# A change to a kernel

A Trainium2 kernel in raw Bass. Each change is traced through the code before it is run; then its result is given, and at the end why.

## The inputs

From the reference program:

~~~python
kernel_name = 'mk_gnn_preln_d4_gnn_r32_c52d49'
~~~

The reference program's inputs, by name, type and shape:

~~~text
x: float32 [3125, 64]
src: int32 [53125]
dst: int32 [53125]
edge_attr_64: float32 [53125, 64]
edge_attr_8: float32 [53125, 8]
edge_type_64: int32 [53125]
edge_weight: float32 [53125]
L0_gnn_relation_emb: float32 [64, 64]
L0_gnn_W: float32 [128, 64]
L1_gnn_Wk1: float32 [64, 64]
L1_gnn_Wk2: float32 [64, 64]
L1_gnn_Wk3: float32 [64, 576]
L1_gnn_Wv1: float32 [64, 64]
L1_gnn_Wv2: float32 [64, 64]
L1_gnn_Wv3: float32 [64, 576]
L1_gnn_W_logit: float32 [128, 4]
L1_gnn_W_out: float32 [576, 64]
L2_gnn_W1: float32 [64, 64]
L2_gnn_b1: float32 [64]
L2_gnn_gamma: float32 [64]
L2_gnn_beta: float32 [64]
L2_gnn_W2: float32 [64, 64]
L2_gnn_b2: float32 [64]
L3_gnn_W_self: float32 [64, 64]
L3_gnn_b_self: float32 [64]
L3_gnn_W_neigh: float32 [64, 64]
L3_gnn_b_neigh: float32 [64]
L3_gnn_W_var: float32 [64, 64]
L3_gnn_b_var: float32 [64]
~~~

## The kernel

This version passes the check below. Parts that the changes do not touch are left out, as marked.

~~~python
import concourse.bass as bass
from concourse import mybir
from contextlib import ExitStack
F32 = mybir.dt.float32
I32 = mybir.dt.int32
BF16 = mybir.dt.bfloat16
ALU = mybir.AluOpType
ACT = mybir.ActivationFunctionType
AX = mybir.AxisListType
ds = bass.ds
PE, DVE, ACTIVATION, SP = (mybir.EngineType.PE, mybir.EngineType.DVE, mybir.EngineType.Activation,
                           mybir.EngineType.SP)
N, E, D = 3125, 53125, 64
P = 128
BLOCKS = -(-N // P)
NP = BLOCKS * P
TILES = -(-E // P)
STEPS = TILES + BLOCKS - 1
U = 4
GROUPS = STEPS // U
RING = 2
ITERS = GROUPS // RING
TGROUPS = TILES // U
TITERS = TGROUPS // RING
TPAD = TILES + RING * U
Q = 110
W = 4 * P
EPAD = E + P + 123
NONE = 16384
BIG = 1.0e30
AGG = 72
BANK = 512
# ... lines 33 to 37 left out
        self.sb, self.pb, self.sem, self.a, self.out, self.ctx = sb, pb, sem, a, out, ctx
# ... lines 39 to 42 left out
    def __init__(self, eng, sem, base=0):
        self.eng, self.sem, self.base, self.n = eng, sem, base, 0
# ... lines 45 to 48 left out
    def link(self, ins):
        self.inc(ins)
        self.eng.wait_ge(self.sem, self.base + self.n)
def apart(eng, sem):
    eng.sem_inc(sem, 1)
def bc(ap, shape):
    return ap.broadcast_to(shape)
def some(nc, engine, row, at, n, max_val):
    return nc.values_load_multi_w_load_instructions(row[0:1, ds(at, n)], engines=[engine], min_val=0,
                                                    max_val=max_val)[1]
def blocks_at(nc, engine, blk, g, groups=1):
    return some(nc, engine, blk[:, 0, :], g * U, U * groups, BLOCKS - 1)
def columns_at(nc, engine, blk, g, groups=1):
    return some(nc, engine, blk[:, 1, :], g * U, U * groups, 4 * BANK - AGG)
def program(nc, a, out):
    with ExitStack() as ctx:
        def sb(name, shape, dt=F32, stack=ctx):
            return stack.enter_context(nc.sbuf_tensor(name, shape, dt))
        def pb(name, shape, stack):
            return stack.enter_context(nc.psum_tensor(name, shape, F32))
        used = []
        def sem(name):
            used.append(nc.alloc_semaphore(name))
            return used[-1]
# ... lines 73 to 78 left out
        c.s_apart = nc.alloc_semaphore("apart")
        c.iota = sb("iota", [P, P])
        c.iota_p = sb("iota_p", [P, 1])
        c.ident = sb("ident", [P, P])
# ... lines 83 to 87 left out
        c.penD = sb("penD", [Q, W + 1])
        c.penS = sb("penS", [Q, W + 1])
        c.edge0 = sb("edge0", [1, STEPS + U], I32)
        c.deg = sb("deg", [P, BLOCKS])
        c.tick = sb("tick", [P, 1])
        rows = nc.dram_tensor("rows", (NP, D), F32, kind="Internal").ap()
        c.rows_flat, c.rows = rows, rows.rearrange("(b p) d -> p b d", p=P)
# ... lines 95 to 99 left out
        c.loc_dram = nc.dram_tensor("loc_dram", ((STEPS + U) * P,), F32, kind="Internal").ap()
# ... lines 101 to 109 left out
def layernorm_relu(v, V, act_root, x, h, t):
# ... lines 111 to 115 left out
    v.link(V.tensor_reduce(t.s[:], t.w[:], AX.X, ALU.add))
# ... lines 117 to 120 left out
def blocks_of(ps, width):
    for j in range(4):
# ... lines 123 to 133 stand in the diff
        rrow = sb(name + "rrow", [1, 2, Q], F32, st)
        erow = sb(name + "erow", [1, 2, Q], F32, st)
        carry = sb(name + "carry", [1, 2, Q + 2], F32, st)
        ccol = sb(name + "ccol", [Q, 2], F32, st)
        ps_x = pb(name + "ps_x", [Q, W], st)
        ps_r = pb(name + "ps_r", [1, 2, Q], st)
        ps_e = pb(name + "ps_e", [1, 2, Q], st)
        ps_c = pb(name + "ps_c", [Q, 2], st)
        ps_b = pb(name + "ps_b", [P, 4, Q], st)
# ... lines 143 to 153 stand in the diff
            v.link(V.memset(carry[:], -BIG))
            V.tensor_copy(ccol[:], runs[:]).then_inc(s_run, 1)
# ... lines 156 to 165 stand in the diff
                v.link(V.tensor_tensor_scan(carry[:, 0, 1:Q + 1], rrow[:, 0, :], erow[:, 0, :], -BIG, ALU.add, ALU.max))
                v.link(V.tensor_tensor_scan(carry[:, 1, 1:Q + 1][:, ::-1], rrow[:, 1, :][:, ::-1],
                                            erow[:, 1, :][:, ::-1], -BIG, ALU.add, ALU.max))
# ... lines 169 to 179 stand in the diff
        @block.scalar
# ... lines 181 to 187 stand in the diff
            pe.wait_ge(s_run, 1)
            for o in range(2):
# ... lines 190 to 198 stand in the diff
                pe.wait_ge(s_cr, n + 1)
                T.transpose(ps_c[:, 0:1], carry[:, 0, 0:Q], c.ident[0:1, 0:1])
# ... lines 201 to 207 stand in the diff
    sb, sem = c.sb, c.sem
    loc, blk = (c.locD, c.blkD) if order == "dst" else (c.locS, c.blkS)
    with st:
        H = [sb(f"{name}H{h}", [P, U, P], F32, st) for h in range(RING)]
# ... lines 212 to 214 left out
        block = st.enter_context(nc.Block(name))
        @block.vector
        def _(dve):
            V = nc.vector
            with dve.Fori(0, ITERS) as i:
                for h in range(RING):
                    at = (i * RING + h) * U
                    dve.wait_ge(s_used, i * RING + h + 1)
                    V.tensor_tensor(H[h][:], bc(c.iota[:, None, :], [P, U, P]),
                                    bc(loc[:, ds(at, U)].unsqueeze(2), [P, U, P]), ALU.is_equal).then_inc(s_y, 1)
# ... lines 225 to 227 left out
        def _(act):
            with act.Fori(0, ITERS) as i:
                for h in range(RING):
                    at = (i * RING + h) * U
                    act.wait_ge(s_used, i * RING + h + 1)
                    apart(act, c.s_apart)
                    nc.scalar.copy(Y[h][:, :, D:D + 1], EX[:, ds(at, U), :]).then_inc(s_e, 1)
                    if squares:
                        nc.scalar.activation(Y2[h][:], G[:, ds(at, U), :], ACT.Square).then_inc(s_e, 1)
# ... lines 237 to 256 left out
def layer0(nc, c):
    sb, pb, sem, a = c.sb, c.pb, c.sem, c.a
    st = ExitStack()
    full = [P, BLOCKS, D]
    with st:
        G = sb("l0G", [P, STEPS, D], F32, st)
        L = sb("l0L", [P, STEPS, 1], F32, st)
# ... lines 264 to 274 left out
            def _(sp):
                sp.dma_start(WT[:], a["l0_WT"]).then_inc(s_w, 16)
                sp.dma_start(relT[:], a["l0_relT"]).then_inc(s_w, 16)
# ... lines 278 to 290 left out
            def _(act):
                act.wait_ge(s_q, 1)
                nc.scalar.activation(t.s[:], t.s[:], ACT.Sqrt).then_inc(s_r, 1)
            @block.tensor
            def _(pe):
                pe.wait_ge(s_w, 32)
                nc.tensor.matmul(ps_rw[:, 0:D], WT[:, 0:D], relT[:], start=True, stop=True)
                nc.tensor.matmul(ps_rw[:, D:2 * D], WT[:, D:2 * D], relT[:], start=True, stop=True).then_inc(s_rw, 1)
# ... lines 299 to 329 left out
                    def _(act):
                        act.wait_ge(s_q, 1)
                        nc.scalar.activation(t.s[:], t.s[:], ACT.Sqrt).then_inc(s_r, 1)
def layer0_tables(nc, c, name, emb, T1, RW):
    sb, pb, sem = c.sb, c.pb, c.sem
    with ExitStack() as st:
        rows = sb(name + "rows", [P, BLOCKS, 2 * D], F32, st)
# ... lines 337 to 339 left out
        s_t = sem(name + "t"); s_c = sem(name + "c"); s_m = sem(name + "m"); s_v = sem(name + "v"); s_o = sem(name + "o")
        groups = [(b, min(4, BLOCKS - b)) for b in range(0, BLOCKS, 4)]
        block = st.enter_context(nc.Block(name))
# ... lines 343 to 358 left out
        def _(act):
            for j, (b, n) in enumerate(groups):
                act.wait_ge(s_t, j + 1)
                if j >= 2:
                    act.wait_ge(s_m, j - 1)
                nc.scalar.copy(eT[j % 2][:, 0:n * P], ps_t[j % 2][:, 0:n * P]).then_inc(s_c, 1)
        @block.vector
        def _(dve):
            V = nc.vector
            v = Chain(dve, s_v)
            v.link(V.tensor_copy(rows[:, :, 0:D], emb[:]))
            for j, (b, n) in enumerate(groups):
                dve.wait_ge(s_m, j + 1)
                m = ps_m[j % 2][:, 0:n * P].rearrange("p (b f) -> p b f", f=P)
                v.link(V.tensor_copy(T1[:, b:b + n, :], m[:, :, 0:D]))
                v.link(V.tensor_copy(rows[:, b:b + n, D:], m[:, :, D:]))
        @block.sync
        def _(sp):
            sp.wait_ge(s_v, 1 + 2 * len(groups))
            sp.dma_start(c.table.rearrange("(b p) f -> p b f", p=P), rows[:]).then_inc(s_o, 16)
            sp.wait_ge(s_o, 16)
def layer0_logits(nc, c, name, G, L, T1, typ):
    sb, pb, sem = c.sb, c.pb, c.sem
    with ExitStack() as st:
        R = [sb(f"{name}R{h}", [P, U, 2 * D], F32, st) for h in range(RING)]
        H = [sb(f"{name}H{h}", [P, U, P], F32, st) for h in range(RING)]
        HT = [sb(f"{name}HT{h}", [P, W], F32, st) for h in range(RING)]
# ... lines 386 to 389 left out
        ps_h = [pb(f"{name}ps_h{h}", [P, W], st) for h in range(RING)]
        ps_s = [pb(f"{name}ps_s{h}", [P, BANK], st)[:, 0:U * D].rearrange("p (u d) -> p u d", u=U) for h in range(RING)]
        s_idx = sem(name + "idx"); s_g = [sem(f"{name}g{h}") for h in range(RING)]
        s_h = sem(name + "h"); s_t = sem(name + "t"); s_tc = sem(name + "tc"); s_s = sem(name + "s")
        s_used = sem(name + "used"); s_keep = sem(name + "keep"); s_v = sem(name + "v")
        block = st.enter_context(nc.Block(name))
        @block.gpsimd
        def _(pool):
            with pool.Fori(0, ITERS) as i:
                for h in range(RING):
                    pool.wait_ge(s_idx, i * RING + h + 1)
                    apart(pool, c.s_apart)
                    for k in range(U):
                        nc.gpsimd.indirect_dma_start(
                            out=R[h][:, k, :], out_offset=None, in_=c.table,
                            in_offset=bass.IndirectOffsetOnAxis(ap=idx[h][:, k:k + 1], axis=0)).then_inc(s_g[h], 16)
# ... lines 406 to 464 left out
    sb, pb, sem = c.sb, c.pb, c.sem
# ... lines 466 to 470 left out
        s_t = sem(name + "t"); s_c = sem(name + "c"); s_m = sem(name + "m"); s_v = sem(name + "v")
        groups = [(b, min(4, BLOCKS - b)) for b in range(0, BLOCKS, 4)]
        block = st.enter_context(nc.Block(name))
# ... lines 474 to 493 left out
        def _(act):
            q = 0
            for j, (b, n) in enumerate(groups):
                if j >= 2:
                    act.wait_ge(s_m, j - 1)
                for i in range(n_t):
                    act.wait_ge(s_t, q + 1)
                    nc.scalar.copy(eT[j % 2][:, i, 0:n * P], ps_t[q % 2][:, 0:n * P]).then_inc(s_c, 1)
                    q += 1
# ... lines 503 to 517 left out
    sem = c.sem
# ... lines 519 to 532 left out
        def _(act):
            act.wait_ge(s_q, 1)
            nc.scalar.activation(t.s[:], t.s[:], ACT.Sqrt).then_inc(s_r, 1)
        @block.sync
        def _(sp):
            sp.wait_ge(s_h, 1)
            sp.dma_start(c.rows, h[:]).then_inc(s_o, 16)
            sp.wait_ge(s_o, 16)
def layer2(nc, c):
    sb, sem, a = c.sb, c.sem, c.a
    full = [P, BLOCKS, D]
    st = ExitStack()
    with st:
        src = sb("l2src", [P, STEPS + U], I32, st)
# ... lines 547 to 556 left out
        s_in = sem("l2_in"); s_v = sem("l2_v"); s_q = sem("l2_q"); s_r = sem("l2_r")
        with nc.Block("l2_start") as block:
            @block.sync
            def _(sp):
                sp.dma_start(src[:], c.src_dram).then_inc(s_in, 16)
                sp.dma_start(val[:].rearrange("p s f -> p (s f)"), c.val_dram).then_inc(s_in, 16)
                for i in range(2):
                    sp.dma_start(Wt[i][:], a[f"l2_W{i + 1}"]).then_inc(s_in, 16)
                for i, k in enumerate(("l2_b1", "l2_gamma", "l2_beta", "l2_b2")):
                    sp.dma_start(row[:, i, :], a[k].partition_broadcast(P)).then_inc(s_in, 16)
                sp.wait_ge(s_in, 16 * 8)
# ... lines 568 to 579 left out
            def _(act):
                act.wait_ge(s_q, 1)
                nc.scalar.activation(t.s[:], t.s[:], ACT.Sqrt).then_inc(s_r, 1)
        norm_and_table(nc, c, "l2n", h, t, scale=dinv)
        for conv in range(2):
# ... lines 585 to 590 left out
                    def _(dve):
                        V = nc.vector
                        v = Chain(dve, s_v)
                        for b, view in blocks_of(ps, D):
                            v.link(V.tensor_tensor(y[:, b, :], view, h[:, b, :], ALU.add))
                        v.link(V.tensor_tensor(y[:], y[:], bc(dinv[:].unsqueeze(2), full), ALU.mult))
# ... lines 597 to 601 left out
            s_h = sem("l2b_h"); s_o = sem("l2b_o")
# ... lines 603 to 626 left out
                def _(act):
                    act.wait_ge(s_q, 1)
                    nc.scalar.activation(mean[:], mean[:], ACT.Sqrt).then_inc(s_r, 1)
                @block.tensor
                def _(pe):
                    for j in range(2):
                        pe.wait_ge(s_s, j + 1)
                        nc.tensor.matmul(ps[:, j, :], c.ones[:], sums[:], start=True, stop=True).then_inc(s_m, 1)
                @block.sync
                def _(sp):
                    sp.wait_ge(s_h, 1)
                    sp.dma_start(c.rows, h[:]).then_inc(s_o, 16)
                    sp.wait_ge(s_o, 16)
def gathered_sums(nc, c, name, src, val, ps):
    sb, sem = c.sb, c.sem
    with ExitStack() as st:
        R = [sb(f"{name}R{h}", [P, U, D], F32, st) for h in range(RING)]
        H = [sb(f"{name}H{h}", [P, U, P], F32, st) for h in range(RING)]
# ... lines 645 to 648 left out
        block = st.enter_context(nc.Block(name))
        @block.gpsimd
        def _(pool):
            gather(nc, c, pool, c.rows_flat, R, idx, s_idx, s_g)
        @block.scalar
        def _(act):
            with act.Fori(0, ITERS) as i:
                for h in range(RING):
                    g = i * RING + h
                    act.wait_ge(s_taken, g + 1)
                    apart(act, c.s_apart)
                    nc.scalar.copy(idx[h][:], src[:, ds(g * U, U)]).then_inc(s_idx, 1)
# ... lines 661 to 699 left out
def layer3(nc, c):
    sb, sem, a = c.sb, c.sem, c.a
    full = [P, BLOCKS, D]
    st = ExitStack()
    with st:
        src = sb("l3src", [P, STEPS + U], I32, st)
        h = sb("l3h", full, F32, st)
        G = sb("l3G", [P, STEPS, D], F32, st)
        L = sb("l3L", [P, STEPS, 1], F32, st)
# ... lines 709 to 713 left out
        s_in = sem("l3_in"); s_v = sem("l3_v")
        with nc.Block("l3_start") as block:
            @block.sync
            def _(sp):
                sp.dma_start(src[:], c.src_dram).then_inc(s_in, 16)
                for i, k in enumerate(("self", "neigh", "var")):
                    sp.dma_start(Wt[i][:], a[f"l3_WT_{k}"]).then_inc(s_in, 16)
                    sp.dma_start(row[:, i, :], a[f"l3_b_{k}"].partition_broadcast(P)).then_inc(s_in, 16)
                sp.wait_ge(s_in, 16 * 7)
            @block.vector
            def _(dve):
                v = Chain(dve, s_v)
                dve.wait_ge(s_in, 16 * 7)
                for i in (1, 2):
                    v.link(nc.vector.tensor_tensor(row[:, 0, :], row[:, 0, :], row[:, i, :], ALU.add))
# ... lines 729 to 734 left out
                def _(dve):
                    v = Chain(dve, s_v)
                    for b, view in blocks_of(ps, D + 1):
                        v.link(nc.vector.tensor_copy(mean[:, b, :], view))
# ... lines 739 to 763 left out
def layer3_logits(nc, c, src, x, G, L, ps):
    sb, pb, sem = c.sb, c.pb, c.sem
    name = "l3a"
    with ExitStack() as st:
# ... lines 768 to 786 stand in the diff
            def indices(g, h):
                act.wait_ge(s_used, g + 1)
                act.wait_ge(s_keep, g + 1)
# ... lines 790 to 806 stand in the diff
        @block.vector
        def _(dve):
            V = nc.vector
# ... lines 810 to 818 stand in the diff
                    g = i * RING + h
                    dve.wait_ge(s_sum, g + RING)
# ... lines 821 to 826 stand in the diff
                    v.link(V.tensor_reduce(e[:], S[:], AX.X, ALU.add))
                    v.link(V.tensor_scalar(L[:, ds(g * U, U), 0], e[:], D ** -0.5, None, ALU.mult))
        @block.tensor
        def _(pe):
            T = nc.tensor
            for j in range(4):
                T.matmul(ps[:, j * BANK:(j + 1) * BANK], c.zeros[:, 0:P], c.zeros[:], start=True, stop=True)
            pe.wait_ge(s_one, RING)
# ... lines 835 to 845 stand in the diff
                                    .rearrange("p a d -> p (a d)"), start=True, stop=True)
                last.then_inc(s_q, 1)
            dst_rows(0, 0)
            with pe.Fori(0, ITERS) as i:
                for h in range(RING):
# ... lines 851 to 856 stand in the diff
                                        skip_group_check=True)
                    last.then_inc(s_sum, 1)
HEADS = 4
HEAD_D = [(max(0, (F1 // HEADS * n - D) // 8), (F1 // HEADS * (n + 1) - D) // 8) for n in range(HEADS)]
OUTER = 8 * D
def layer1(nc, c):
# ... lines 863 to 868 stand in the diff
        src = sb("l1src", [P, STEPS + U], I32, st)
        val = sb("l1val", [P, STEPS, 9], F32, st)
        L = sb("l1L", [P, STEPS, HEADS], F32, st)
        WE = sb("l1WE", [P, STEPS, HEADS + 1], F32, st)
        W1 = sb("l1W1", [D, P], F32, st)
        W2 = sb("l1W2", [P, P], F32, st)
        K3, V3 = (sb(f"l1{k}", [D, F1], F32, st) for k in ("K3", "V3"))
        Wl = sb("l1Wl", [P, HEADS], F32, st)
        s_in = sem("l1_in"); s_w2 = sem("l1_w2")
        with nc.Block("l1_start") as block:
            @block.sync
            def _(sp):
                sp.dma_start(src[:], c.src_dram).then_inc(s_in, 16)
                sp.dma_start(val[:].rearrange("p s f -> p (s f)"), c.val_dram).then_inc(s_in, 16)
                sp.wait_ge(s_w2, 1)
                for t_, k in ((W1[:, 0:D], "Wk1"), (W2[0:D, 0:D], "Wk2"), (K3[:], "Wk3"), (W1[:, D:P], "Wv1"),
                              (W2[D:P, D:P], "Wv2"), (V3[:], "Wv3"), (Wl[:], "W_logit")):
                    sp.dma_start(t_, a["l1_" + k]).then_inc(s_in, 16)
                sp.wait_ge(s_in, 16 * 9)
            @block.vector
            def _(dve):
                nc.vector.memset(W2[:], 0.0).then_inc(s_w2, 1)
        with ExitStack() as keys:
            h = sb("l1h", full, F32, keys)
            sh2 = sb("l1sh2", [P, STEPS, 8], F32, keys)
            t = Scratch(s=sb("l1s", [P, BLOCKS], F32, keys), w=sb("l1w", full, F32, keys))
            norm_and_table(nc, c, "l1n", h, t)
            with nc.Block("l1_squares") as block:
# ... lines 897 to 904 stand in the diff
            def _(dve):
                V = nc.vector
                v = Chain(dve, s_v)
                v.link(V.tensor_tensor(WE[:, :, 0:HEADS], L[:], bc(val[:, :, 0:1], [P, STEPS, HEADS]), ALU.mult))
                v.link(V.tensor_copy(WE[:, :, HEADS:HEADS + 1], val[:, :, 0:1]))
                v.link(V.tensor_scalar(pos[:], WE[:, :, 0:HEADS], 0.0, None, ALU.is_gt))
                V.tensor_scalar(L[:], WE[:, :, 0:HEADS], 1e-34, None, ALU.max).then_inc(s_q, 1)
                dve.wait_ge(s_r, 1)
                v.link(V.tensor_tensor(L[:], L[:], pos[:], ALU.mult))
            @block.scalar
            def _(act):
                act.wait_ge(s_q, 1)
                nc.scalar.activation(L[:], L[:], ACT.Sqrt).then_inc(s_r, 1)
# ... lines 918 to 924 stand in the diff
        R = [sb(f"{name}R{h}", [P, U, D], F32, st) for h in range(RING)]
        loc = [sb(f"{name}loc{h}", [P, W], F32, st) for h in range(RING)]
        HT = [sb(f"{name}HT{h}", [P, W], F32, st) for h in range(RING)]
# ... lines 928 to 932 left out
        m = [sb(f"{name}m{j}", [P, D, 8], F32, st) for j in range(2)]
# ... lines 934 to 945 stand in the diff
        s_h = sem(name + "h"); s_q = sem(name + "q")
        s_z = sem(name + "z"); s_m1 = sem(name + "m1"); s_m2 = sem(name + "m2"); s_a1 = sem(name + "a1")
# ... lines 948 to 954 stand in the diff
            Gp = nc.gpsimd
            def onehot(g, h, loads):
                pool.wait_ge(s_loc[h], loads * 16)
                apart(pool, c.s_apart)
                Gp.tensor_scalar(HT[h][:], loc[h][:], c.iota_p[:, 0:1], None, ALU.is_equal).then_inc(s_h, 1)
            def rows(g, h):
                pool.wait_ge(s_idx, g + 1)
                apart(pool, c.s_apart)
# ... lines 963 to 966 left out
            def groups(i):
                for h in range(RING):
                    g = i * RING + h
                    if not (isinstance(i, int) and h == 0):
                        pool.wait_ge(s_q, g)
                    onehot(g + 1, (h + 1) % RING, i + 1 + (h + 1) // RING)
                    rows(g + 1, (h + 1) % RING)
                    if not isinstance(i, int):
                        pool.wait_ge(s_st, g - 1)
# ... lines 976 to 981 left out
            with pool.Fori(1, ITERS) as i:
                groups(i)
            pool.wait_ge(s_g[0], (ITERS + 1) * (16 * U))
        @block.sync
        def _(sp):
            def edges(g, h):
                sp.wait_ge(s_m1, g + 1)
                e0 = some(nc, SP, c.edge0, g * U, U, E)
                for k in range(U):
# ... lines 991 to 998 stand in the diff
                    sp.wait_ge(s_g[h], (i + 1) * (16 * U))
                    sp.dma_start(G[:, ds(g * (U * D), U * D)], R[h][:].rearrange("p u d -> p (u d)")
# ... lines 1001 to 1007 stand in the diff
            sp.wait_ge(s_loc[0], 16 * (ITERS + 1))
        @block.scalar
        def _(act):
            A = nc.scalar
            def groups(i):
                for h in range(RING):
                    g = i * RING + h
                    start = isinstance(i, int) and h == 0
                    act.wait_ge(s_z, g + RING)
                    if not start:
                        act.wait_ge(s_G[(h + 1) % RING], (i + h) * 16)
                    apart(act, c.s_apart)
                    A.copy(idx[(h + 1) % RING][:], src[:, ds((g + 1) * U, U)]).then_inc(s_idx, 1)
                    act.wait_ge(s_m1, g + RING + 2)
                    A.activation(g1[:], ps_m[:], ACT.Gelu_apprx_tanh).then_inc(s_a1, 1)
                    if not start:
                        act.wait_ge(s_st, g)
                        A.copy(scT[:], ps_s[:]).then_inc(s_stc, 1)
                        act.wait_ge(s_hid[(h + 1) % RING], (i + h) * 16)
# ... lines 1027 to 1048 stand in the diff
                    dve.wait_ge(s_q, g + 1)
# ... lines 1050 to 1055 stand in the diff
                    V.tensor_tensor(scal[h][:, :, 0:D], z[h][:], ps_0, ALU.mult).then_inc(s_scal0, 1)
                    for k in range(U + 1):
                        s = g * U + k
                        if k < U:
                            dve.wait_ge(s_k, s + 1)
                            if not (isinstance(i, int) and h == 0 and k < 2):
                                dve.wait_ge(s_v, s - 1)
                            V.tensor_tensor(m[k % 2][:], ps_d[k % 2][:].rearrange("p (d s) -> p d s", s=8),
                                            bc(sh2[:, ds(s, 1), :], [P, D, 8]), ALU.mult).then_inc(s_d, 1)
# ... lines 1065 to 1078 stand in the diff
            def first_layer(h, loads):
                pe.wait_ge(s_ea[h], loads * (16 * U))
                T.matmul(ps_m[:], W1[:], ea[h][:], start=True, stop=True).then_inc(s_m1, 1)
            def second_layer(g):
                pe.wait_ge(s_a1, g + 1)
                T.matmul(ps_m[:], W2[:], g1[:], start=True, stop=True).then_inc(s_m2, 1)
            def dst_rows(g, h):
                blk = blocks_at(nc, PE, c.blkD, g)
                pe.wait_ge(s_h, g + RING + 1)
# ... lines 1088 to 1091 left out
                last.then_inc(s_q, 1)
# ... lines 1093 to 1099 left out
            def channels(s, k, h):
                pe.wait_ge(s_d, s + 1)
                T.matmul(ps_d[k % 2][:], g2[h][0:D, k * P:(k + 1) * P], K3[:, D:F1], start=True, stop=True
                         ).then_inc(s_k, 1)
            def turn(g, h):
                pe.wait_ge(s_scal, g + 1)
# ... lines 1106 to 1118 stand in the diff
                    after_first = not (isinstance(i, int) and h == 0)
                    hn = (h + 1) % RING
# ... lines 1121 to 1125 left out
                    second_layer(g + 1)
                    channels(g * U + 2, 2, h)
# ... lines 1128 to 1134 stand in the diff
            first_layer(0, 1)
            second_layer(0)
            dst_rows(0, 0)
            plain_channels(0, 0, False)
            groups(0)
# ... lines 1140 to 1146 stand in the diff
    M = D + HEADS + 1
    with ExitStack() as st:
        R = [sb(f"{name}R{h}", [P, U, D], F32, st) for h in range(RING)]
        H = [sb(f"{name}H{h}", [P, U, P], F32, st) for h in range(RING)]
# ... lines 1151 to 1161 left out
        s_h = sem(name + "h"); s_hu = sem(name + "hu"); s_k = sem(name + "k"); s_0 = sem(name + "0"); s_v = sem(name + "v")
        s_y0 = sem(name + "y0"); s_d = sem(name + "d"); s_seg = sem(name + "seg")
        s_acc = sem(name + "acc"); s_x = sem(name + "x"); s_z = sem(name + "z"); s_xs = sem(name + "xs")
        block = st.enter_context(nc.Block(name))
        @block.gpsimd
        def _(pool):
            pool.sem_inc(s_x, RING)
            with pool.Fori(0, ITERS) as i:
                for h in range(RING):
# ... lines 1171 to 1174 left out
                    for n, (d0, d1) in enumerate(HEAD_D):
                        nc.gpsimd.tensor_tensor(xa[h][:, :, d0:d1], R[h][:, :, d0:d1],
                                                bc(A[:, ds(at, U), n:n + 1], [P, U, d1 - d0]), ALU.mult).then_inc(s_v, 1)
                    nc.gpsimd.tensor_tensor(x0[h][:], R[h][:], bc(A[:, ds(at, U), 0:1], [P, U, D]),
                                            ALU.mult).then_inc(s_x, 1)
# ... lines 1180 to 1187 left out
        def _(sp):
            with sp.Fori(0, ITERS) as i:
                for h in range(RING):
                    g = i * RING + h
                    sp.wait_ge(s_hu, g + 1)
                    sp.dma_start(g2[h][:], hidden[:, ds(g * W, W)]).then_inc(s_g2[h], 16)
                    sp.wait_ge(s_x, g + 1)
                    sp.dma_start(R[h][:].rearrange("p u d -> p (u d)"), G[:, ds(g * (U * D), U * D)]
                                 ).then_inc(s_R[h], 16)
        @block.vector
        def _(dve):
# ... lines 1199 to 1206 left out
            def groups(i):
# ... lines 1208 to 1237 left out
        def _(pe):
# ... lines 1239 to 1244 left out
            def groups(i):
# ... lines 1246 to 1270 left out
def layer1_output(nc, c, acc):
    sb, pb, sem, a = c.sb, c.pb, c.sem, c.a
    name = "l1o"
    Z = OUTER + D
    with ExitStack() as st:
# ... lines 1276 to 1282 left out
        s_in = sem(name + "in"); s_v = sem(name + "v"); s_q = sem(name + "q"); s_r = sem(name + "r")
        s_s = sem(name + "s"); s_t = sem(name + "t"); s_c = sem(name + "c"); s_o = sem(name + "o")
        s_x = sem(name + "x")
        block = st.enter_context(nc.Block(name))
        @block.sync
        def _(sp):
            sp.dma_start(Wo[:, 0:4, :], a["l1_W_out"][D:F1, :].rearrange("(c p) o -> p c o", p=P)).then_inc(s_in, 16)
            sp.dma_start(Wo[0:D, 4, :], a["l1_W_out"][0:D, :]).then_inc(s_in, 16)
# ... lines 1291 to 1338 left out
        def _(sp):
            sp.dma_start(c.out.rearrange("(b p) d -> p b d", p=P), c.x[:]).then_inc(s_out, 16)
            sp.wait_ge(s_out, 16)
def prepare(nc, c):
    st, banks = ExitStack(), ExitStack()
    sb, pb, sem, a = c.sb, c.pb, c.sem, c.a
    NB = BLOCKS
    with st:
        recD = sb("recD", [P, STEPS + U, 4], I32, st)
        frecD = sb("frecD", [P, STEPS, 9], F32, st)
# ... lines 1349 to 1366 left out
        before = sb("before", [P, P], F32, st)
        after = sb("after", [P, P], F32, st)
# ... lines 1369 to 1372 left out
        HT = [sb(f"HT{h}", [P, W], F32, st) for h in range(RING)]
# ... lines 1374 to 1392 left out
        s_in = sem("p_in"); s_fill = sem("p_fill"); s_fill0 = sem("p_fill0")
        s_v = sem("p_v"); s_cntp = sem("p_cntp"); s_cnt = sem("p_cnt"); s_off = sem("p_off")
        s_rec = sem("p_rec"); s_frec = sem("p_frec")
# ... lines 1396 to 1398 left out
        s_selr = sem("p_sel_ready"); s_idx = sem("p_idx"); s_vl = sem("p_vl"); s_ht = sem("p_turned_onehots")
# ... lines 1400 to 1402 left out
        block = banks.enter_context(nc.Block("prepare"))
        @block.sync
        def _(sp):
            sp.dma_start(srcI[:], a["edges_by_partition"]).then_inc(s_in, 16)
            sp.dma_start(dstI[:], a["dst_by_partition"]).then_inc(s_in, 16)
            sp.dma_start(c.x[:], a["x"].rearrange("(b p) d -> p b d", p=P)).then_inc(s_in, 16)
            sp.wait_ge(s_fill0, 2)
# ... lines 1410 to 1420 stand in the diff
                             ).then_inc(s_row[h], 16)
            for h in range(RING):
# ... lines 1423 to 1458 left out
        def _(act):
            act.wait_ge(s_off, 1)
            with act.Fori(0, GROUPS) as g:
                e0 = some(nc, ACTIVATION, c.edge0, g * U, U, E)
                for k in range(U):
# ... lines 1464 to 1473 stand in the diff
            V = nc.vector
            v.link(V.memset(c.recS[:], 0))
# ... lines 1476 to 1481 left out
            dve.wait_ge(s_in, 48)
            dve.wait_ge(s_const, CONSTS)
            src = srcI[:, :, 0]
# ... lines 1485 to 1553 left out
            def turned_onehot(h, n):
                dve.wait_ge(s_vl, n)
                V.tensor_scalar(HT[h][:], low[:], c.iota_p[:, 0:1], None, ALU.is_equal).then_inc(s_ht, 1)
# ... lines 1557 to 1663 left out
    st = ExitStack()
    sb, pb, sem = c.sb, c.pb, c.sem
# ... lines 1666 to 1675 left out
        s_loc = sem("k_loc"); s_lt = sem("k_loc_turned"); s_ltc = sem("k_loc_copied")
        s_out = sem("k_out"); s_srcc = sem("k_srcs"); s_rs = sem("k_records"); s_v = sem("k_v"); s_key = sem("k_key"); s_t = sem("k_turned")
        s_c = sem("k_copied"); s_prev = sem("k_prev"); s_pen = sem("k_pen"); s_nxt = sem("k_next")
        block = st.enter_context(nc.Block("slots"))
# ... lines 1680 to 1691 left out
        def _(act):
            act.wait_ge(s_lt, 1)
            nc.scalar.copy(LT[:], ps_loc[:]).then_inc(s_ltc, 1)
# ... lines 1695 to 1739 left out
    src, dst, typ = (np.asarray(inputs[k]) for k in ("src", "dst", "edge_type_64"))
# ... lines 1741 to 1769 left out
~~~

## The check

Each version is built for the chip and then run in the instruction-level simulator with its race detector on. The run must end, and the outputs must be finite and agree with the reference within bounds. A version can fail by a data race, a semaphore race, a deadlock, NaN or inf, wrong values, a read of memory that it has not written, or a refusal by the build. The simulator fills memory that was never written with NaN and refuses most reads of bytes that still belong to an earlier tile. The race detector takes semaphore waits and drains, with what follows from them, as order. Queue order serves between TensorE's matmuls and transposes, except in the row-tile case below; on another engine it does not order a compute instruction's write after an earlier compute instruction's read, whatever the distance. It also counts as data races, when nothing orders them, two engines on one PSUM bank and 32-partition quadrant, reads included; two matmuls from different row tiles of one tiling mode into one bank and quadrant; and two Pool instructions in which different Q7 cores both read or both write the same 16 partitions, the cores being counted from each operand's start partition. A wait on an engine's compute instruction covers its earlier compute instructions. Most reads of SBUF or PSUM bytes last written under another tensor's name are refused, padding included.

## Change 1, to the kernel above

~~~diff
--- before.py
+++ after.py
@@ -123,11 +123,11 @@
         n = min(7, BLOCKS - 7 * j)
         yield (slice(7 * j, 7 * j + n),
                ps[:, j * BANK:j * BANK + n * AGG].rearrange("p (b f) -> p b f", f=AGG)[:, :, 0:width])
-def segment_exp(nc, c, name, L, pen, heads):
+def segment_exp(nc, c, name, L, pen, heads, rows=None):
     st = ExitStack()
     sb, pb, sem = c.sb, c.pb, c.sem
     with st:
-        X = sb(name + "X", [Q, W], F32, st)
+        X = sb(name + "X", [Q, heads, W], F32, st)
         F = sb(name + "F", [Q, W], F32, st)
         B = sb(name + "B", [Q, W], F32, st)
         runs = sb(name + "runs", [Q, 2], F32, st)
@@ -143,11 +143,17 @@
         s_v = sem(name + "v"); s_run = sem(name + "run"); s_rr = sem(name + "rr")
         s_x = sem(name + "x"); s_e = sem(name + "e"); s_er = sem(name + "er"); s_cr = sem(name + "cr")
         s_cc = sem(name + "cc"); s_m = sem(name + "m"); s_ex = sem(name + "ex"); s_b = sem(name + "b")
-        s_done = sem(name + "done")
+        s_done = sem(name + "done"); s_in = sem(name + "in")
         block = st.enter_context(nc.Block(name))
+        if rows is not None:
+            @block.sync
+            def _(sp):
+                sp.dma_start(X[:], rows).then_inc(s_in, 16)
         @block.vector
         def _(dve):
             V = nc.vector
+            if rows is not None:
+                dve.wait_ge(s_in, 16)
             v = Chain(dve, s_v)
             v.link(V.tensor_reduce(runs[:, 0:1], pen[:, 0:W], AX.X, ALU.min))
             v.link(V.tensor_reduce(runs[:, 1:2], pen[:, 1:W + 1], AX.X, ALU.min))
@@ -156,10 +162,12 @@
             dve.wait_ge(s_rr, 1)
             v.link(V.tensor_copy(rrow[:], ps_r[:]))
             for n in range(heads):
-                dve.wait_ge(s_x, n + 1)
-                v.link(V.tensor_copy(X[:], ps_x[:]))
-                v.link(V.tensor_tensor_scan(F[:], pen[:, 0:W], X[:], -BIG, ALU.add, ALU.max))
-                v.link(V.tensor_tensor_scan(B[:, ::-1], pen[:, 1:W + 1][:, ::-1], X[:, ::-1], -BIG, ALU.add, ALU.max))
+                x = X[:, n, :]
+                if rows is None:
+                    dve.wait_ge(s_x, n + 1)
+                    v.link(V.tensor_copy(x, ps_x[:]))
+                v.link(V.tensor_tensor_scan(F[:], pen[:, 0:W], x, -BIG, ALU.add, ALU.max))
+                v.link(V.tensor_tensor_scan(B[:, ::-1], pen[:, 1:W + 1][:, ::-1], x[:, ::-1], -BIG, ALU.add, ALU.max))
                 dve.sem_inc(s_e, 1)
                 dve.wait_ge(s_er, n + 1)
                 v.link(V.tensor_copy(erow[:], ps_e[:]))
@@ -169,11 +177,11 @@
                 dve.sem_inc(s_cr, 1)
                 dve.wait_ge(s_cc, n + 1)
                 v.link(V.tensor_copy(ccol[:], ps_c[:]))
-                v.link(V.tensor_tensor_scan(F[:], pen[:, 0:W], X[:], ccol[:, 0:1], ALU.add, ALU.max))
-                v.link(V.tensor_tensor_scan(B[:, ::-1], pen[:, 1:W + 1][:, ::-1], X[:, ::-1], ccol[:, 1:2],
+                v.link(V.tensor_tensor_scan(F[:], pen[:, 0:W], x, ccol[:, 0:1], ALU.add, ALU.max))
+                v.link(V.tensor_tensor_scan(B[:, ::-1], pen[:, 1:W + 1][:, ::-1], x[:, ::-1], ccol[:, 1:2],
                                             ALU.add, ALU.max))
                 v.link(V.tensor_tensor(F[:], F[:], B[:], ALU.max))
-                V.tensor_tensor(X[:], X[:], F[:], ALU.subtract).then_inc(s_m, 1)
+                V.tensor_tensor(x, x, F[:], ALU.subtract).then_inc(s_m, 1)
                 dve.wait_ge(s_b, n + 1)
                 V.tensor_copy(L[:, 0:STEPS, n].rearrange("p (q j) -> p j q", j=4), ps_b[:]).then_inc(s_done, 1)
                 dve.wait_ge(s_done, n + 1)
@@ -181,7 +189,7 @@
         def _(act):
             for n in range(heads):
                 act.wait_ge(s_m, n + 1)
-                nc.scalar.activation(X[:], X[:], ACT.Exp).then_inc(s_ex, 1)
+                nc.scalar.activation(X[:, n, :], X[:, n, :], ACT.Exp).then_inc(s_ex, 1)
         @block.tensor
         def _(pe):
             T = nc.tensor
@@ -190,9 +198,10 @@
                 last = T.transpose(ps_r[:, o, :], runs[:, o:o + 1], c.ident[0:Q, 0:Q])
             last.then_inc(s_rr, 1)
             for n in range(heads):
-                for j in range(4):
-                    last = T.transpose(ps_x[:, j * P:(j + 1) * P], L[:, j:STEPS:4, n], c.ident[:])
-                last.then_inc(s_x, 1)
+                if rows is None:
+                    for j in range(4):
+                        last = T.transpose(ps_x[:, j * P:(j + 1) * P], L[:, j:STEPS:4, n], c.ident[:])
+                    last.then_inc(s_x, 1)
                 pe.wait_ge(s_e, n + 1)
                 T.transpose(ps_e[:, 0, :], F[:, W - 1:W], c.ident[0:Q, 0:Q])
                 T.transpose(ps_e[:, 1, :], B[:, 0:1], c.ident[0:Q, 0:Q]).then_inc(s_er, 1)
@@ -201,7 +210,7 @@
                 T.transpose(ps_c[:, 1:2], carry[:, 1, 2:Q + 2], c.ident[0:1, 0:1]).then_inc(s_cc, 1)
                 pe.wait_ge(s_ex, n + 1)
                 for j in range(4):
-                    last = T.transpose(ps_b[:, j, :], X[:, j * P:(j + 1) * P], c.ident[0:Q, 0:Q])
+                    last = T.transpose(ps_b[:, j, :], X[:, n, j * P:(j + 1) * P], c.ident[0:Q, 0:Q])
                 last.then_inc(s_b, 1)
 def weighted_sums(nc, c, name, order, G, EX, ps, squares=False):
     st = ExitStack()
@@ -768,19 +777,30 @@
         R = [sb(f"{name}R{h}", [P, U, D + 1], F32, st) for h in range(RING)]
         H = [sb(f"{name}H{h}", [P, U, P], F32, st) for h in range(RING)]
         HT = [sb(f"{name}HT{h}", [P, W], F32, st) for h in range(RING)]
+        loc = [sb(f"{name}loc{h}", [P, W], F32, st) for h in range(RING)]
         idx = [sb(f"{name}idx{h}", [P, U], I32, st) for h in range(RING)]
         S = sb(name + "S", [P, U, D], F32, st)
         e = sb(name + "e", [P, U], F32, st)
-        ps_h = [pb(f"{name}ps_h{h}", [P, W], st) for h in range(RING)]
         ps_q = [pb(f"{name}ps_q{h}", [P, BANK], st)[:, 0:U * D].rearrange("p (u d) -> p u d", u=U) for h in range(RING)]
         s_idx = sem(name + "idx"); s_g = [sem(f"{name}g{h}") for h in range(RING)]
-        s_h = sem(name + "h"); s_t = sem(name + "t"); s_tc = sem(name + "tc"); s_q = sem(name + "q")
+        s_loc = [sem(f"{name}loc{h}") for h in range(RING)]
+        s_h = sem(name + "h"); s_ht = sem(name + "ht"); s_q = sem(name + "q")
         s_used = sem(name + "used"); s_keep = sem(name + "keep"); s_v = sem(name + "v"); s_sum = sem(name + "sum")
         s_one = sem(name + "one")
         block = st.enter_context(nc.Block(name))
         @block.gpsimd
         def _(pool):
             gather(nc, c, pool, c.rows_flat, R, idx, s_idx, s_g)
+        @block.sync
+        def _(sp):
+            def node_rows(g, h):
+                sp.wait_ge(s_ht, g + 1)
+                sp.dma_start(loc[h][:], c.loc_dram[ds(g * W, W)].partition_broadcast(P)).then_inc(s_loc[h], 16)
+            node_rows(0, 0)
+            with sp.Fori(0, ITERS) as i:
+                for h in range(RING):
+                    node_rows(i * RING + (h + 1), (h + 1) % RING)
+            sp.wait_ge(s_loc[0], 16 * (ITERS + 1))
         @block.scalar
         def _(act):
             A = nc.scalar
@@ -790,17 +810,12 @@
                 act.wait_ge(s_sum, g + 1)
                 apart(act, c.s_apart)
                 A.copy(idx[h][:], src[:, ds(g * U, U)]).then_inc(s_idx, 1)
-            def turned(g, h):
-                act.wait_ge(s_t, g + 1)
-                A.copy(HT[h][:], ps_h[h][:]).then_inc(s_tc, 1)
             act.sem_inc(s_keep, RING)
             indices(0, 0)
-            turned(0, 0)
             with act.Fori(0, ITERS) as i:
                 for h in range(RING):
                     g = i * RING + h
                     indices(g + 1, (h + 1) % RING)
-                    turned(g + 1, (h + 1) % RING)
                     act.wait_ge(s_g[h], (i + 1) * (16 * U))
                     apart(act, c.s_apart)
                     A.copy(G[:, ds(g * U, U), :], R[h][:, :, 0:D]).then_inc(s_keep, 1)
@@ -810,9 +825,14 @@
             def onehot(g, h):
                 V.tensor_tensor(H[h][:], bc(c.iota[:, None, :], [P, U, P]),
                                 bc(c.locD[:, ds(g * U, U)].unsqueeze(2), [P, U, P]), ALU.is_equal).then_inc(s_h, 1)
+            def turned_onehot(h, loads):
+                dve.wait_ge(s_loc[h], loads * 16)
+                V.tensor_scalar(HT[h][:], loc[h][:], c.iota_p[:, 0:1], None, ALU.is_equal).then_inc(s_ht, 1)
             for h in range(RING):
                 V.memset(R[h][:, :, D:D + 1], 1.0).then_inc(s_one, 1)
             dve.sem_inc(s_used, RING)
+            dve.sem_inc(s_ht, RING)
+            turned_onehot(0, 1)
             onehot(0, 0)
             with dve.Fori(0, ITERS) as i:
                 for h in range(RING):
@@ -821,6 +841,7 @@
                     onehot(g + 1, (h + 1) % RING)
                     v = Chain(dve, s_v, g * 2)
                     dve.wait_ge(s_q, g + 1)
+                    turned_onehot((h + 1) % RING, i + 1 + (h + 1) // RING)
                     dve.wait_ge(s_g[h], (i + 1) * (16 * U))
                     V.tensor_tensor(S[:], ps_q[h], R[h][:, :, 0:D], ALU.mult).then_inc(s_used, 1)
                     dve.wait_ge(s_used, g + RING + 1)
@@ -835,11 +856,7 @@
             pe.sem_inc(s_sum, RING)
             def dst_rows(g, h):
                 blk = blocks_at(nc, PE, c.blkD, g)
-                pe.wait_ge(s_h, g + 1)
-                for k in range(U):
-                    last = T.transpose(ps_h[h][:, k * P:(k + 1) * P], H[h][:, k, :], c.ident[:])
-                last.then_inc(s_t, 1)
-                pe.wait_ge(s_tc, g + 1)
+                pe.wait_ge(s_ht, g + RING + 1)
                 pe.wait_ge(s_used, g + 1)
                 for k in range(U):
                     last = T.matmul(ps_q[h][:, k, :], HT[h][:, k * P:(k + 1) * P], x[:, ds(blk[k], 1), :]
@@ -851,6 +868,7 @@
                     g = i * RING + h
                     dst_rows(g + 1, (h + 1) % RING)
                     cols = columns_at(nc, PE, c.blkD, g)
+                    pe.wait_ge(s_h, g + 1)
                     pe.wait_ge(s_g[h], (i + 1) * (16 * U))
                     for k in range(U):
                         last = T.matmul(ps[:, ds(cols[k], D + 1)], H[h][:, k, :], R[h][:, k, :], start=False, stop=True,
@@ -863,6 +881,7 @@
     sb, sem, a = c.sb, c.sem, c.a
     full = [P, BLOCKS, D]
     G = nc.dram_tensor("l1_G", (P, STEPS * D), F32, kind="Internal").ap()
+    logits = nc.dram_tensor("l1_logits", (HEADS, Q * W), F32, kind="Internal").ap()
     hidden = nc.dram_tensor("l1_hidden", (D, STEPS * P), F32, kind="Internal").ap()
     st = ExitStack()
     with st:
@@ -897,8 +916,8 @@
                 @block.vector
                 def _(dve):
                     nc.vector.tensor_tensor(sh2[:], val[:, :, 1:9], val[:, :, 1:9], ALU.mult)
-            layer1_logits(nc, c, src, h, sh2, L, G, hidden, W1, W2, K3, Wl)
-        segment_exp(nc, c, "l1e", L, c.penD, HEADS)
+            layer1_logits(nc, c, src, h, sh2, logits, G, hidden, W1, W2, K3, Wl)
+        segment_exp(nc, c, "l1e", L, c.penD, HEADS, logits.rearrange("n (q f) -> q n f", q=Q))
         s_v = sem("l1w_v"); s_q = sem("l1w_q"); s_r = sem("l1w_r")
         with nc.sbuf_tensor("l1pos", [P, STEPS, HEADS], F32) as pos, nc.Block("l1_weights") as block:
             @block.vector
@@ -918,7 +937,7 @@
         acc = sb("l1acc", [P, BLOCKS, F1 + HEADS + 1], F32, st)
         layer1_values(nc, c, val, L, WE, G, hidden, V3, acc)
         layer1_output(nc, c, acc)
-def layer1_logits(nc, c, src, x, sh2, L, G, hidden, W1, W2, K3, Wl):
+def layer1_logits(nc, c, src, x, sh2, logits, G, hidden, W1, W2, K3, Wl):
     sb, pb, sem, a = c.sb, c.pb, c.sem, c.a
     name = "l1a"
     with ExitStack() as st:
@@ -934,12 +953,13 @@
         scal = [sb(f"{name}scal{h}", [P, U, P], F32, st) for h in range(RING)]
         k1 = [sb(f"{name}k1{h}", [P, U, D], F32, st) for h in range(RING)]
         scT = sb(name + "scT", [P, W], F32, st)
+        lrow = [sb(f"{name}lrow{h}", [HEADS, W], F32, st) for h in range(RING)]
         ps_m = pb(name + "ps_m", [P, W], st)
         ps_q = pb(name + "ps_q", [P, BANK], st)[:, 0:U * D].rearrange("p (u d) -> p u d", u=U)
         ps_d = [pb(f"{name}ps_d{j}", [P, OUTER], st) for j in range(2)]
         ps_0 = pb(name + "ps_0", [P, BANK], st)[:, 0:U * D].rearrange("p (u d) -> p u d", u=U)
         ps_s = pb(name + "ps_s", [P, W], st)
-        ps_l = pb(name + "ps_l", [P, BANK], st)[:, 0:U * HEADS].rearrange("p (u n) -> p u n", u=U)
+        ps_l = pb(name + "ps_l", [HEADS, W], st)
         s_idx = sem(name + "idx"); s_g = [sem(f"{name}g{h}") for h in range(RING)]
         s_G = [sem(f"{name}G{h}") for h in range(RING)]; s_ea = [sem(f"{name}ea{h}") for h in range(RING)]
         s_loc = [sem(f"{name}loc{h}") for h in range(RING)]
@@ -948,7 +968,7 @@
         s_a2 = sem(name + "a2"); s_k = sem(name + "k"); s_0 = sem(name + "0"); s_d = sem(name + "d"); s_v = sem(name + "v")
         s_scal0 = sem(name + "scal0"); s_scal = sem(name + "scal"); s_st = sem(name + "st")
         s_stc = sem(name + "stc"); s_l = sem(name + "l")
-        s_L = sem(name + "L"); s_hid = [sem(f"{name}hid{h}") for h in range(RING)]
+        s_L = sem(name + "L"); s_Ld = [sem(f"{name}Ld{h}") for h in range(RING)]; s_hid = [sem(f"{name}hid{h}") for h in range(RING)]
         block = st.enter_context(nc.Block(name))
         @block.gpsimd
         def _(pool):
@@ -991,8 +1011,10 @@
                     sp.dma_start(ea[h][:, k * P:(k + 1) * P], a["l1_edges"][:, ds(e0[k], P)]).then_inc(s_ea[h], 16)
                 sp.wait_ge(s_h, g + 1)
                 sp.dma_start(loc[h][:], c.loc_dram[ds(g * W, W)].partition_broadcast(P)).then_inc(s_loc[h], 16)
-            edges(0, 0)
-            with sp.Fori(0, ITERS) as i:
+            def store_logits(g, h):
+                sp.wait_ge(s_L, g + 1)
+                sp.dma_start(logits[:, ds(g * W, W)], lrow[h][:]).then_inc(s_Ld[h], 16)
+            def groups(i):
                 for h in range(RING):
                     g = i * RING + h
                     edges(g + 1, (h + 1) % RING)
@@ -1001,7 +1023,15 @@
                                  ).then_inc(s_G[h], 16)
                     sp.wait_ge(s_a2, g + 1)
                     sp.dma_start(hidden[:, ds(g * W, W)], g2[h][D:P, :]).then_inc(s_hid[h], 16)
+                    if not (isinstance(i, int) and h == 0):
+                        store_logits(g - 1, (h + 1) % RING)
+            edges(0, 0)
+            groups(0)
+            with sp.Fori(1, ITERS) as i:
+                groups(i)
+            store_logits(GROUPS - 1, 1)
             for h in range(RING):
+                sp.wait_ge(s_Ld[h], 16 * ITERS)
                 sp.wait_ge(s_G[h], 16 * ITERS)
                 sp.wait_ge(s_hid[h], 16 * ITERS)
             sp.wait_ge(s_ea[0], 16 * U * (ITERS + 1))
@@ -1027,22 +1057,29 @@
                         apart(act, c.s_apart)
                     act.wait_ge(s_m2, g + 2)
                     A.activation(g2[(h + 1) % RING][:], ps_m[:], ACT.Gelu_apprx_tanh).then_inc(s_a2, 1)
+                    if not start:
+                        keep_logits(g - 1, (h + 1) % RING, i + h - 1)
+            def keep_logits(g, h, stored):
+                if not isinstance(stored, int) or stored > 0:
+                    act.wait_ge(s_Ld[h], stored * 16)
+                    apart(act, c.s_apart)
+                act.wait_ge(s_l, g + 1)
+                A.copy(lrow[h][:], ps_l[:]).then_inc(s_L, 1)
             A.copy(idx[0][:], src[:, 0:U]).then_inc(s_idx, 1)
             act.wait_ge(s_m1, RING + 1)
             A.activation(g1[:], ps_m[:], ACT.Gelu_apprx_tanh).then_inc(s_a1, 1)
             act.wait_ge(s_m2, 1)
             A.activation(g2[0][:], ps_m[:], ACT.Gelu_apprx_tanh).then_inc(s_a2, 1)
             groups(0)
-            with act.Fori(1, ITERS) as i:
+            groups(1)
+            with act.Fori(2, ITERS) as i:
                 groups(i)
             act.wait_ge(s_st, GROUPS)
             A.copy(scT[:], ps_s[:]).then_inc(s_stc, 1)
+            keep_logits(GROUPS - 1, 1, ITERS - 1)
         @block.vector
         def _(dve):
             V = nc.vector
-            def logits(g):
-                dve.wait_ge(s_l, g + 1)
-                V.tensor_scalar(L[:, ds(g * U, U), :], ps_l, 1.0, None, ALU.mult).then_inc(s_L, 1)
             def groups(i):
                 for h in range(RING):
                     g = i * RING + h
@@ -1050,6 +1087,7 @@
                     dve.wait_ge(s_g[h], (i + 1) * (16 * U))
                     if not isinstance(i, int):
                         dve.wait_ge(s_scal, g - 1)
+                        dve.wait_ge(s_st, g - 1)
                     V.tensor_tensor(z[h][:], ps_q, R[h][:], ALU.mult).then_inc(s_z, 1)
                     dve.wait_ge(s_z, g + RING + 1)
                     dve.wait_ge(s_0, g + 1)
@@ -1065,14 +1103,11 @@
                         if k:
                             dve.wait_ge(s_d, s + 2)
                             V.tensor_reduce(k1[h][:, k - 1, :], m[(k - 1) % 2][:], AX.X, ALU.add).then_inc(s_v, 1)
-                    if not (isinstance(i, int) and h == 0):
-                        logits(g - 1)
             dve.sem_inc(s_z, RING)
             dve.sem_inc(s_d, 2)
             groups(0)
             with dve.Fori(1, ITERS) as i:
                 groups(i)
-            logits(GROUPS - 1)
         @block.tensor
         def _(pe):
             T = nc.tensor
@@ -1106,13 +1141,11 @@
                 for k in range(U):
                     last = T.transpose(ps_s[:, k * P:(k + 1) * P], scal[h][:, k, :], c.ident[:])
                 last.then_inc(s_st, 1)
-            def logits(g, read):
+            def project(g, read):
                 pe.wait_ge(s_stc, g + 1)
                 if read:
                     pe.wait_ge(s_L, g)
-                for k in range(U):
-                    last = T.matmul(ps_l[:, k, :], scT[:, k * P:(k + 1) * P], Wl[:], start=True, stop=True)
-                last.then_inc(s_l, 1)
+                T.matmul(ps_l[:], Wl[:], scT[:], start=True, stop=True).then_inc(s_l, 1)
             def groups(i):
                 for h in range(RING):
                     g = i * RING + h
@@ -1128,7 +1161,7 @@
                     dst_rows(g + 1, hn)
                     channels(g * U + 3, 3, h)
                     if after_first:
-                        logits(g - 1, not (isinstance(i, int) and h == 1))
+                        project(g - 1, not (isinstance(i, int) and h == 1))
                     plain_channels(g + 1, hn, True)
             pe.sem_inc(s_m1, RING)
             pe.sem_inc(s_h, RING)
@@ -1140,7 +1173,7 @@
             with pe.Fori(1, ITERS) as i:
                 groups(i)
             turn(GROUPS - 1, 1)
-            logits(GROUPS - 1, True)
+            project(GROUPS - 1, True)
 def layer1_values(nc, c, val, A, WE, G, hidden, V3, acc):
     sb, pb, sem, a = c.sb, c.pb, c.sem, c.a
     name = "l1v"
@@ -1410,11 +1443,21 @@
             sp.dma_start(c.recS_dram.rearrange("(p s) f -> p (s f)", p=P),
                          c.recS[:, 0:STEPS, :].rearrange("p s f -> p (s f)")).then_inc(s_fill, 16)
             rows = a["src_by_tile"]
+            def values(g):
+                e0 = some(nc, SP, c.edge0, g * U, U, E)
+                for k in range(U):
+                    sp.dma_start(frecD[:, ds(g * U + k, 1), :].rearrange("p a f -> p (a f)"),
+                                 a["edge_values"][ds(e0[k], P), :]).then_inc(s_frec, 16)
+            sp.wait_ge(s_off, 1)
             with sp.Fori(0, TITERS) as i:
                 for h in range(RING):
+                    values(i * RING + h)
                     sp.wait_ge(s_rowu, i * RING + h + 1)
                     sp.dma_start(row[h][:], rows[ds((i * RING + h) * W, W)].partition_broadcast(P)
                                  ).then_inc(s_row[h], 16)
+            with sp.Fori(TGROUPS, GROUPS) as g:
+                values(g)
+            sp.wait_ge(s_frec, 16 * STEPS)
             for h in range(RING):
                 sp.wait_ge(s_rowu, TGROUPS + h + 1)
                 sp.dma_start(row[h][:], rows[(TGROUPS + h) * W:(TGROUPS + h + 1) * W].partition_broadcast(P)
@@ -1464,10 +1507,7 @@
                     s = g * U + k
                     act.dma_start(recD[:, ds(s, 1), :].rearrange("p a f -> p (a f)"),
                                   a["edges"][ds(e0[k], P), :]).then_inc(s_rec, 16)
-                    act.dma_start(frecD[:, ds(s, 1), :].rearrange("p a f -> p (a f)"),
-                                  a["edge_values"][ds(e0[k], P), :]).then_inc(s_frec, 16)
             act.wait_ge(s_rec, 16 * STEPS)
-            act.wait_ge(s_frec, 16 * STEPS)
         @block.vector
         def _(dve):
             v = Chain(dve, s_v)
~~~

### Trace

1. Hunks in order.
 - `segment_exp`: new `rows`; `X` becomes [Q, heads, W]; new `s_in`; one DMA fills `X` when `rows` is given; `ps_x` is used only without `rows`.
 - `layer3_logits`: `ps_h` and `HT` copies by ACT go; `loc`, `s_loc`, `s_ht`, an SP loader and a DVE `turned_onehot` come; PE waits change.
 - `layer1`: DRAM tensor `logits` [4, 56320]; `L` no longer passed to `layer1_logits`.
 - `layer1_logits`: `lrow`, `s_Ld`, `ps_l` [4, 512]; SP stores logits; ACT runs `keep_logits` and peels `groups(1)`; DVE loses `logits` and gains an `s_st` wait; PE `project`.
 - `prepare`: the `edge_values` loads move from ACT's queue to SP's.

2. Constants. TILES = 416, STEPS = 440, GROUPS = 110, ITERS = 55, TGROUPS = 104, TITERS = 52, and Q*W = 110*512 = 56320 = STEPS*P.

3. `segment_exp`: does the new layout agree with the old one? The old `X[q, j*P+p]` was `L[p, 4q+j, n]`. The store puts group g at `ds(g * W, W)`, with k*P+p inside it, so q = g and j = k. The view `n (q f) -> q n f` is [110, 4, 512], the shape of `X`. DVE waits `s_in` ≥ 16 before any scan, ACT follows through `s_m`, and PE through `s_e` and `s_ex`. `L` in layer 1 is written for every step and head by the `ps_b` copy before `l1_weights` reads it. The removed `s_x` wait only guarded `ps_x`, which has no writer in this mode.

4. `layer3_logits`: is `loc[h]` reloaded too early? SP `node_rows(g)` waits `s_ht` ≥ g+1; the base is 2, so g=2 needs 3, that is `turned_onehot` of group 0, the last reader of `loc[0]`. HT: DVE at group g waits `s_q` ≥ g+1 before writing `HT` for g+1; `dst_rows(g-1)`, the last reader of that slot, is covered. PE waits `s_ht` ≥ g+3 for group g, which is g+1 real increments. Loads for slot 0 are 1 + 55 = 56, matching `16 * (ITERS + 1)`; slot 1's 55th load is waited for by DVE at the last trip. `H` now gets `pe.wait_ge(s_h, g + 1)` before the matmul, replacing the wait that stood in `dst_rows`. `onehot(g+1)` overwrites `H` only after `s_sum` ≥ g+2, which covers the matmuls of g-1. The last `loc` group is 110, ending at element 111*512 = 56832, exactly (440+4)*128. These places are in order.

5. `prepare`: 104 groups on SP in the first loop, 6 in the second, 440 loads, and `s_frec` ≥ 16*440 at the end. `s_off` is waited for before `edge0` is read. SP then depends on DVE passing `s_off` before any row load; DVE's order there is left out, so no verdict rests on it.

6. `layer1_logits`, operands. `T.matmul(ps_l[:], Wl[:], scT[:])`: K = 128, M = 4, N = 512, one full bank. ACT copies it to `lrow` [4, 512], and SP stores four rows. Legal.

7. Slot counts of `keep_logits(g - 1, (h + 1) % RING, i + h - 1)`: earlier uses of the slot are floor((g-1)/2), which equals i+h-1 for both h. The last call uses 54, right for slot 1. SP's 110 stores split 55 and 55. The intended counts are sound, provided each group calls it.

8. Does each group call it? ACT now runs `groups(0)`, `groups(1)`, then `act.Fori(2, ITERS)`. The unchanged body holds `start = isinstance(i, int) and h == 0`. For `groups(1)`, i is the Python int 1, so at h=0 (g=2) `start` is True. Before the change only i=0 was an int. So at g=2 ACT skips:
 - `act.wait_ge(s_G[(h + 1) % RING], (i + h) * 16)`, that is `s_G[1]` ≥ 16;
 - `act.wait_ge(s_st, g)` and the `scT` copy of group 1;
 - `act.wait_ge(s_hid[1], 16)`;
 - `keep_logits(1, 1, 0)`.

9. Consequence for `R[1]`. SP at g=1 starts the DMA `G <- R[1]`, with `s_G[1]`. ACT at g=2 writes `idx[1]` and raises `s_idx` to 4 without waiting for it. Pool at g=2 calls `rows(3, 1)`, waits `s_idx` ≥ 4 and gathers into `R[1]`. Does anything else order the gather after the store's read? Pool's `s_loc[1]` ≥ 32 is for a DMA that SP issues later, but the Trainium skill's DMA page says completion is not FIFO per issuing engine and gives the completion semaphore as the order an author has. ACT at g=1 waited on `s_G[0]` only; DVE's `z(1)` orders DVE's own read, not the DMA's. No printed line orders the pair.

10. Consequence for `g2[1]`. SP's DMA `hidden <- g2[1][D:P]` of group 1 raises `s_hid[1]`. ACT at g=2 writes `g2[1]` for group 3 after `s_m2` ≥ 4 alone, which says nothing of that DMA. A second unordered pair.

11. Do these accesses run at all? SP leaves g=1 once `s_L` ≥ 1, met by ACT at g=1 after PE's `project(0)`. SP then issues `edges(3)`, so `s_loc[1]` reaches 32; Pool makes onehot 3 and gathers. PE at g=2 runs `second_layer(3)` on `s_a1` ≥ 4 (initial 1, then one each at g=0, 1, 2), so ACT's write of `g2[1]` runs too.

12. What follows on PE? At g=2 `project(1)` waits `s_stc` ≥ 2, but only group 0's copy has raised it, to 1. ACT's next copy is at g=3, behind `s_m1` ≥ 3+2+2 = 7. PE has given 2 + 4 (first layers 0 to 3) = 6, and first layer 4 belongs to PE's trip 3. PE and ACT therefore wait on each other for ever, and SP sits at `store_logits(1)` on `s_L` ≥ 2.

13. Weighing. One cause, two faults: the stale `start` flag drops two DMA waits and one `scT` copy. The hang is certain, at `project(1)`. The unordered gather into `R[1]` and write of `g2[1]` are equally certain; the `g2[1]` write can run before PE's stop, because `second_layer(3)` precedes `project(1)`, and the gather does not depend on `project(1)`. A detector that works by order and not by timing should meet a data race first, with the deadlock close behind as the alternative report.

Verdict before the run: it fails with a data race (chance of passing: 3 in 100).

### Result

The version deadlocked.

~~~text
DeadlockException: Deadlock detected!
simulate(): machine quiescent with 8 timeline(s) still parked — deadlock:
  Core 0: ACT waits for PE, PE waits for ACT.
  The program has branches, so an instruction said to be still to come may never run.
  Core 0: ACT is stuck at I-4036 (Activation, kernel.py:1052): l1am1 (Sem120) is 6 and must be >= 7. PE I-4614 (Matmult, kernel.py:1116) adds 1 on each pass of its loop, and PE is stuck in that loop at I-4717; 1 more instruction would add to it.
  Core 0: PE is stuck at I-4717 (RegisterAlu, just before kernel.py:1148): l1astc (Sem131) is 1 and must be >= 2. ACT I-4038 (TensorCopy, kernel.py:1055) would add 1, but comes 1 instruction after I-4036, where ACT is stuck; 3 more instructions would add to it.
  Core 0: DVE is stuck at I-4276 (TensorTensor, kernel.py:1094): l1a0 (Sem125) is 3 and must be >= 4. PE I-4725 (Matmult, kernel.py:1133) would add 1, but comes 6 instructions after I-4717, where PE is stuck; 1 more instruction would add to it.
  Core 0: PL is stuck at I-3618 (EventSemaphore, just before kernel.py:979): l1aloc0 (Sem115) is 32 and must be >= 48. SP I-3973 (DMACopy, kernel.py:1013) would add 16, but comes 22 instructions after I-9473, where SP is stuck.
  Core 0: SP is stuck at I-9473 (FusedRegOps, just before kernel.py:1016): l1aL (Sem133) is 1 and must be >= 2. ACT I-4046 (TensorCopy, kernel.py:1067) would add 1, but comes 5 instructions after I-4036, where ACT is stuck; 3 more instructions would ad
~~~

## Trying a fix

Steps 8 and 12 already found this: `groups(1)` makes `start` true at g=2, so a `scT` copy is skipped. PE is stuck with l1astc 1, needing 2; ACT with l1am1 6, needing 7; SP with l1aL 1, needing 2. The message is cut after SP's entry.

~~~diff
--- before.py
+++ after.py
@@ -1043,5 +1043,5 @@
                 for h in range(RING):
                     g = i * RING + h
-                    start = isinstance(i, int) and h == 0
+                    start = isinstance(i, int) and i == 0 and h == 0
                     act.wait_ge(s_z, g + RING)
                     if not start:
~~~

At g=2 the patch restores both DMA waits, the `scT` copy and `keep_logits(1, 1, 0)`, so `s_stc` and `s_L` both reach 2. Group 3 still sees stored = 1. The peel only spares the zero-count wait on `s_Ld`. No buffer is added. The remaining risk lies in code the hang hid: the logits stores, `segment_exp` with `rows`, and perhaps `layer3_logits`; their printed counts hold. Chance of passing: 88 in 100.

The patched version passed the check.

The pass confirms that the extra test `i == 0` cures the fault: at g=2 ACT makes the copy, calls `keep_logits` and takes both DMA waits again. The patched version was not run on a chip. The waits on `s_G[1]`, `s_st` and `s_hid[1]` that it restores are ones the kernel had before change 1, and the wait on `s_l` comes with the `keep_logits` call that change 1 itself meant to make. It gives up no part of the change, and no other printed place needs mending. The rest of change 1 passed as a whole; no run tested its hunks singly.

## Why change 1 failed

The deciding rule is semaphore arithmetic, from the code and the message: a wait whose increment lies behind it never ends. Before change 1 only `groups(0)` was called with a Python int, so `isinstance(i, int) and h == 0` picked out the first group alone, and group 2 ran inside the `Fori` with `start` false. A chip executing the same waits would hang too (not run).

The trace in hindsight. Steps 9, 10 and 13 went wrong; steps 8 and 12 had found the cause and predicted the counts. Step 13 then put the data race first: "A detector that works by order and not by timing should meet a data race first". That assumed that the two pairs were unordered. The deadlock was fixed by counts alone and certain on every schedule.

"Equally certain" was also wrong. Within one ring, a later packet's write comes after an earlier packet's read. SP issues `edges(3)` behind both stores of group 1, in the same queue. Pool's `s_loc[1]` ≥ 32 waits for the `loc[1]` load of `edges(3)` before the gather, so step 9 was wrong to set that wait aside: completion out of issue order does not undo this order of a read before a later write. Step 10 called `s_m2` ≥ 4 silent about the `hidden` DMA, but second layer 3 follows first layer 3, which waits on `s_ea[1]` for the `ea[1]` loads of `edges(3)`. This order holds ring by ring, so it needs the later loads to use every ring of the stores. The stores have 128 and 64 partitions, the `loc[1]` load 128 and the `ea[1]` loads 64 rows, as `W1[:]` is [D, P]; by the rule for the engine count on the Trainium skill's DMA page each spreads over 16 engines. The call of first layer 3 is left out, so its load count is inferred. This agrees with the message, which puts ACT past the `g2[1]` write, in group 3, and names no race. The patched version skips neither wait: with `i == 0` in the test, ACT again waits on `s_G[1]` and `s_hid[1]` at g=2.

To carry over. When a further loop trip is peeled with a Python int, recheck every `isinstance(i, int)` test in that engine's body: one meaning "first group" must test the group, and any wait or increment it skips must be recounted on the other engines.
